# A change to a kernel

A Trainium2 kernel in raw Bass. Each change is traced through the code before it is run; then its result is given, and at the end why.

## The inputs

From the reference program:

~~~python
kernel_name = 'mk_macaron_d2_jaxref_r8_43f048'
~~~

The reference program's inputs, by name, type and shape:

~~~text
L0_attn_x: float32 [4, 512, 256]
L0_attn_Wq: float32 [256, 256]
L0_attn_bq: float32 [256]
L0_attn_Bq: float32 [16, 256]
L0_attn_Aq: float32 [256, 16]
L0_attn_Wk: float32 [256, 256]
L0_attn_bk: float32 [256]
L0_attn_Bk: float32 [16, 256]
L0_attn_Ak: float32 [256, 16]
L0_attn_Wv: float32 [256, 256]
L0_attn_bv: float32 [256]
L0_attn_Bv: float32 [16, 256]
L0_attn_Av: float32 [256, 16]
L0_attn_Wo: float32 [256, 256]
L0_attn_bo: float32 [256]
L0_attn_Bo: float32 [16, 256]
L0_attn_Ao: float32 [256, 16]
L0_ffn_W_base: float32 [256, 256]
L0_ffn_b_base: float32 [256]
L0_ffn_W_router: float32 [8, 256]
L0_ffn_A_w: float32 [8, 8, 256]
L0_ffn_B_w: float32 [8, 256, 8]
L1_attn_wq_down: float32 [256, 96]
L1_attn_q_norm_w: float32 [96]
L1_attn_wq_up: float32 [96, 2048]
L1_attn_wq_rope: float32 [96, 1024]
L1_attn_wkv_down: float32 [256, 64]
L1_attn_kv_norm_w: float32 [64]
L1_attn_wkv_up: float32 [64, 4096]
L1_attn_wk_rope: float32 [256, 64]
L1_attn_wo: float32 [2048, 256]
L1_ffn_gate_weight: float32 [32, 128, 256]
L1_ffn_up_weight: float32 [32, 128, 256]
L1_ffn_down_weight: float32 [32, 256, 128]
L1_ffn_topk_idx: int32 [2048, 4]
L1_ffn_topk_weight: float32 [2048, 4]
~~~

## The kernel

This version passes the check below. Parts that the changes do not touch are left out, as marked.

~~~python
from contextlib import ExitStack
import numpy as np
import concourse.bass as bass
from concourse import mybir
F32 = mybir.dt.float32
BF16 = mybir.dt.bfloat16
I32 = mybir.dt.int32
U32 = mybir.dt.uint32
ALU = mybir.AluOpType
ACT = mybir.ActivationFunctionType
AX = mybir.AxisListType.X
ds = bass.ds
P = 128
B, L, D = 4, 512, 256
TILES = B * L // P
TPB = L // P
KD = D // P
class Link:
    def __init__(self, eng, sem, tick=None):
        self.eng, self.sem, self.base, self.n, self.tick = eng, sem, 0, 0, tick
    def body(self, base):
        self.base, self.n = base, 0
    def __call__(self, ins):
        self.n += 1
        ins.then_inc(self.sem, 1)
        self.eng.wait_ge(self.sem, self.base + self.n)
        if self.tick is not None:
            stand(self.eng, self.tick)
def stand(eng, tick):
    eng.sem_inc(tick, 1)
# ... lines 31 to 34 left out
        link(dve.scalar_tensor_tensor(out=t, in0=y, scalar=-0.5, in1=y, op0=ALU.mult, op1=ALU.mult))
        link(dve.tensor_tensor(t, t, v, ALU.mult))
        link(dve.scalar_tensor_tensor(out=y, in0=t, scalar=1.5, in1=y, op0=ALU.add, op1=ALU.mult))
def row_scales(dve, link, r):
    for t in range(TILES):
        ins = dve.bn_aggr(r.mv[:, 2 * t:2 * t + 2], r.stats[:, 6 * t:6 * t + 6])
# ... lines 41 to 49 left out
        ins = dve.bn_stats(r.stats[:, ds(6 * t, 6)], r.x[:, ds(t * D, D)])
# ... lines 51 to 53 left out
        def sb(n, cols):
            return ctx.enter_context(nc.sbuf_tensor(n, [P, cols], F32))
# ... lines 56 to 59 left out
NBLK = 96
# ... lines 61 to 63 left out
        def sb(n, w):
            return ctx.enter_context(nc.sbuf_tensor(f"{tag}_{n}", [P, w], F32))
# ... lines 66 to 69 left out
        ins = dve.bn_aggr(sc.mv[:, 2 * j:2 * j + 2], r.stats[:, 6 * t:6 * t + 6])
# ... lines 71 to 79 left out
def split3(pool, step, src, rest, hi, mid, lo, done):
    step(pool.tensor_copy(hi, src))
    step(pool.tensor_tensor(rest, src, hi, ALU.subtract))
    step(pool.tensor_copy(mid, rest))
    pool.tensor_tensor(lo, rest, mid, ALU.subtract).then_inc(done, 1)
def scatter(pool, c, slot, rows_dram, row, done):
    pool.indirect_dma_start(out=rows_dram, out_offset=bass.IndirectOffsetOnAxis(ap=slot[:, c:c + 1], axis=0),
                            in_=row, in_offset=None).then_inc(done, 16)
H, HD, HPG = 16, 16, 4
GROUPS = B * H // HPG
def first_layer(nc, r, ident, ring, wt, wmain, wlora, iota, bias_qk, bias_v, bias_o, part_dram, slot, rows_dram,
                placed, early, middle, late, experts_in, weight, block_expert, dest, dest_in, table_dram, spare, first_loads,
                route_loads, row_loads, rest_loads):
    E, R = 8, 8
    NM = D + E + E * R
# ... lines 95 to 105 stand in the diff
    def ffn_at(i, p, step):
        for n, at, b in ((1, F1, i + 2), (2, F2, i - 1), (2, F2 - PTS, i - 2)):
            if p == at + step and 0 <= b < B:
                return n, b
        return None
# ... lines 111 to 118 stand in the diff
            out.append(("h",) + ffn_at(i, p, 7))
        if p == QT and 0 <= i + 1 < B:
            out += [("q", i + 1, k) for k in range(KD)]
        if p == AT and 0 <= i - 1 < B:
# ... lines 123 to 128 stand in the diff
        for step, js in ((2, (0, 1)), (3, (2,)), (4, (3,))):
            if ffn_at(i, p, step):
                out += [("m",) + ffn_at(i, p, step) + (j,) for j in js]
        if ffn_at(i, p, 8):
            out += [("l",) + ffn_at(i, p, 8) + (c,) for c in range(2)]
        if QK <= p < QK + 4 and 0 <= i + 1 < B:
            out.append(("qk", i + 1, p - QK))
        if QV <= p < QV + 2 and 0 <= i + 1 < B:
            out.append(("v", i + 1, p - QV))
        if p == OP and 0 <= i - 1 < B:
            out += [("p", i - 1, u) for u in range(2)]
        return out
    points = [(i, p) for i in range(-2, B + 2) for p in range(PTS)]
    t_index = {key: n for n, key in enumerate(k for i, p in points for k in turn_units(i, p))}
    w_index = {key: n for n, key in enumerate(k for i, p in points for k in main_units(i, p))}
    chain = lambda n, b: b + (B if n == 2 else 0)
    with ExitStack() as ctx:
        def sb(n, shape, dt=F32):
            return ctx.enter_context(nc.sbuf_tensor(f"a0_{n}", shape, dt))
        def ps(n, cols=512):
            return ctx.enter_context(nc.psum_tensor(f"a0_{n}", [P, cols], F32))
        def sem(n):
            return ctx.enter_context(nc.semaphore(f"a0_{n}"))
        QS = ring[:, 0:SLOT].bitcast(BF16)
        KS = ring[:, SLOT:2 * SLOT].bitcast(BF16)
        W, CHUNKS = NE * NC, NE * NC // 512
        free = 2 * SLOT
# ... lines 156 to 165 left out
        assert free <= 3 * SLOT
        zero, place = run, dest[:, 0:NC]
        lora_b, lora_a = (ring[0:16, SLOT // 2 + i * 4 * D:SLOT // 2 + (i + 1) * 4 * D] for i in range(2))
        upper, idx = ring[:, 8 * D:8 * D + P], ring[:, 8 * D + P:8 * D + P + NC].bitcast(I32)
        number = sb("number", [P, NC], I32)
        ec = lambda t: t.rearrange("p (e c) -> p e c", c=NC)
        fxT = sb("fxT", [P, TPB * D])
        top, topi, idxf = sb("top", [P, 32]), sb("topi", [P, 32], U32), sb("idxf", [P, 32])
        gap, ex, den, g1, g2 = (sb(n, [P, 4]) for n in ("gap", "ex", "den", "g1", "g2"))
        oh, G = sb("oh", [P, 32]), sb("G", [P, 32])
        hid, hidT = sb("hid", [P, TPB * E * R]), sb("hidT", [E * R + 1, L])
        xn, xT, xd = sb("xn", [P, TPB * D]), sb("xT", [P, KD * L]), sb("xd", [P, TPB * D])
        qf, rest, part = sb("qf", [P, 2 * L]), sb("rest", [P, L]), sb("part", [P, 2 * 3 * L], BF16)
# ... lines 179 to 185 stand in the diff
        psU, psS, psW = ([ps(f"ps{n}{i}") for i in range(2)] for n in "USW")
        psO, psT = ps("psO"), ps("psT")
        (dstep, pstep, ptick, u_ready, u_free, s_ready, exp_done, pv_done, o_copied, t_ready, t_free, w_ready) = (sem(n) for n in (
            "dstep", "pstep", "ptick", "u_ready", "u_free", "s_ready", "exp_done", "pv_done", "o_copied", "t_ready",
# ... lines 190 to 198 stand in the diff
                                         "scanned", "based", "absorbed", "kept", "zeroed", "rows_clear",
                                         "owned", "owner_in", "rows_in", "slots_ready", "place_ready",
                                         "table_clear", "entered"))
        ABSORB = [(k, c) for c in range(4) for k in range(KD)]
        ab_bank = lambda n: (psU + psS)[n % 4][:, 0:D]
        block = ctx.enter_context(nc.Block())
        def turned(eng, key):
            eng.wait_ge(t_ready, t_index[key] + 1)
        def emptied(eng, key):
            eng.wait_ge(t_free, t_index[key] + 1)
        def produced(eng, key):
            eng.wait_ge(w_ready, w_index[key] + 1)
# ... lines 211 to 214 left out
        live = lambda g: 0 <= g < GROUPS
        @block.tensor
        def _(pe):
            w = lambda k, c, a, b: wt[:, (k * 4 + c) * D + a:(k * 4 + c) * D + b]
            def turn(key, blocks):
                n = t_index[key]
                if n >= 1:
                    pe.wait_ge(t_free, n)
                for out, src in blocks:
                    ins = pe.transpose(out, src, ident[:, :])
                ins.then_inc(t_ready, 1)
            def open_bank(key):
                n = w_index[key]
                if n >= 2:
                    pe.wait_ge(w_free[n % 2], n // 2)
            def side(i, p):
# ... lines 231 to 238 stand in the diff
                        turn(key, [(psT[:, (2 * j + k) * P:(2 * j + k + 1) * P],
                                    fxn[:, (2 * u + j) * D + k * P:(2 * u + j) * D + (k + 1) * P]) for j in range(2) for k in range(KD)])
                    elif kind == "h":
                        _, n, b = key
                        pe.wait_ge(h_gated, chain(n, b) + 1)
                        turn(key, [(psT[0:64, j * P:(j + 1) * P], hid[:, j * 64:(j + 1) * 64]) for j in range(TPB)])
                    elif kind == "q":
                        _, b, k = key
                        pe.wait_ge(an_ready, TPB * (b + 1))
                        turn(key, [(psT[:, j * P:(j + 1) * P], xn[:, j * D + k * P:j * D + (k + 1) * P]) for j in range(TPB)])
                    elif kind == "ao":
                        _, b, k = key
                        turn(key, [(psT[:, j * P:(j + 1) * P], AO[:, j * D + k * P:j * D + (k + 1) * P]) for j in range(TPB)])
                    else:
                        pe.wait_ge(o_copied, key[1] + 1)
                        turn(key, [(psT[:, t * P:(t + 1) * P], Osb[:, t * P:(t + 1) * P]) for t in range(TPB)])
# ... lines 255 to 285 left out
                                o = k * L + (2 * u + j) * P
                                ins = pe.matmul(out[:, j * D:(j + 1) * D], xT[:, o:o + P], w(k, 2 if kind == "v" else 3, 0, D),
                                                start=(k == 0), stop=(k == KD - 1))
                    ins.then_inc(w_ready, 1)
            def maximum(g, c, qt):
                n, h, o = 16 * g + 4 * c + qt, (g % 4) * HPG + c, (g // 4 % 2) * SLOT
                if g % 2 == 0 and c == 0 and qt == 0:
                    pe.wait_ge(terms_in[g // 2 % 2], 16 * 12 * (g // 4 + 1))
                if n >= 2:
                    pe.wait_ge(u_free, n - 1)
                pe.matmul(psU[n % 2][:, :], QS[0:NT, o + h * L + qt * P:o + h * L + (qt + 1) * P],
                          KS[0:NT, o + h * L:o + (h + 1) * L], start=True, stop=True).then_inc(u_ready, 1)
# ... lines 298 to 306 stand in the diff
                          QS[0:KC, o + h * L:o + (h + 1) * L], start=True, stop=True).then_inc(s_ready, 1)
            def values(st):
                g, kt = st // 4, st % 4
                if kt == 0:
                    if g >= 1:
                        pe.wait_ge(o_copied, g)
                    if g % 4 == 0:
                        for u in range(2):
                            released(pe, ("v", g // 4, u))
                pe.wait_ge(exp_done, 4 * st + 4)
                for c in range(HPG):
                    o = ((g // 4 % 3) * TPB + kt) * H + (g % 4) * HPG + c
                    ins = pe.matmul(psO[32 * c:32 * c + 32, :], V[:, o * 32:(o + 1) * 32],
                                    Pr[:, ((kt % 2) * 4 + c) * L:((kt % 2) * 4 + c + 1) * L],
                                    start=(kt == 0), stop=(kt == TPB - 1), tile_position=(0, 32 * c),
# ... lines 322 to 342 left out
            pe.wait_ge(hid_ones, 1)
            for i, p in points:
# ... lines 345 to 350 left out
                if i == 0 and p == 0:
                    pe.wait_ge(kept, 8)
                g, kt = 4 * i + p // 8, p // 2 % 4
                for n in (2 * (p % 2), 2 * (p % 2) + 1):
                    if live(g):
                        maximum(g, kt, n)
                    if live(g - 2):
                        score(g - 2, kt, n)
                if p % 2 == 0 and live((4 * (g - 2) + kt - 1) // 4):
                    values(4 * (g - 2) + kt - 1)
                side(i, p)
        @block.scalar
# ... lines 363 to 388 stand in the diff
                        act.copy(hidT[0:64, :], psT[0:64, :]).then_inc(t_free, 1)
                    elif kind == "q":
                        act.copy(xT[:, key[2] * L:(key[2] + 1) * L], psT[:, :]).then_inc(t_free, 1)
                    else:
                        act.activation(AOT[:, key[2] * L:(key[2] + 1) * L], psT[:, :], ACT.Identity,
                                       bias=bias_v[:, key[2]:key[2] + 1], scale=1.0).then_inc(t_free, 1)
                for key in main_units(i, p):
                    kind = key[0]
                    if kind == "m":
                        _, n, b, j = key
                        act.wait_ge(main_read, TPB * chain(n, b) + j + 1)
                        act.copy(hid[:, j * 64:(j + 1) * 64], bank(key)[:, D + E:NM]).then_inc(free_of(key), 1)
                    elif kind == "qk":
                        _, b, c = key
                        produced(act, key)
                        if 4 * b + c >= 2:
                            act.wait_ge(part_ready, 4 * b + c - 1)
# ... lines 406 to 409 left out
                        act.sem_inc(qf_ready, 1)
                    elif kind == "v":
# ... lines 412 to 418 left out
                        act.copy(V[:, o:o + 2 * H * 32].rearrange("p (j c) -> p j c", c=32)[:, :, 0:HD],
# ... lines 420 to 424 left out
                if i == -2 and p == F1 + 5:
                    for q in range(CHUNKS):
                        act.wait_ge(counted, q + 1)
                        c = slice(q * 512, (q + 1) * 512)
                        act.copy(counts[:, c], psU[q % 2][:, :])
                        act.copy(cums[:, c], psS[q % 2][:, :]).then_inc(drained, 1)
            for i, p in points:
                g, kt = 4 * i + p // 8, p // 2 % 4
                for c in (2 * (p % 2), 2 * (p % 2) + 1):
                    if live(g - 2):
                        st = 4 * (g - 2) + kt
# ... lines 436 to 438 left out
                        o = ((kt % 2) * 4 + c) * L
                        act.activation(Pr[:, o:o + L], psS[c % 2][:, :], ACT.Exp).then_inc(exp_done, 1)
                if p % 8 == 0 and live(g - 3):
                    act.wait_ge(pv_done, 4 * (g - 2))
                    if g - 3 >= 1:
                        turned(act, ("o", g - 4))
                    act.copy(Osb[:, :], psO[:, :]).then_inc(o_copied, 1)
                side(i, p)
        @block.vector
        def _(dve):
# ... lines 449 to 458 left out
            def gates(n, b):
# ... lines 460 to 464 left out
                io = iota8.unsqueeze(1).to_broadcast([P, 4, E])
                for c, out in ((0, G), (1, oh)):
                    ic = v3(idxf[:, :], 8)[:, :, c:c + 1].to_broadcast([P, 4, E])
                    ins = dve.tensor_tensor(v3(out[:, :], 8), io, ic, ALU.is_equal)
                link(ins)
                for gt, out in ((g1, G), (g2, oh)):
                    gc = gt[:, :].unsqueeze(2).to_broadcast([P, 4, E])
# ... lines 472 to 477 left out
                dve.tensor_tensor(hv, hv, G[:, :].unsqueeze(2).to_broadcast([P, 32, R]), ALU.mult).then_inc(h_gated, 1)
            def normalise(g):
                turned(dve, ("o", g))
                o = psT[:, :].rearrange("p (t a c) -> p t a c", t=TPB, c=32)
                rc = rec[:, :].rearrange("p (t a) -> p t a", t=TPB)
                link(dve.reciprocal(rc, o[:, :, :, HD]))
                a = (g % 4) * HPG * HD
                ao = AO[:, :].rearrange("p (t f) -> p t f", t=TPB)[:, :, a:a + HPG * HD]
                dve.tensor_tensor(ao.rearrange("p t (a d) -> p t a d", d=HD), o[:, :, :, 0:HD],
                                  rc.unsqueeze(3).to_broadcast([P, TPB, HPG, HD]), ALU.mult).then_inc(t_free, 1)
            def first_rows(b):
# ... lines 489 to 493 left out
                else:
                    turned(dve, ("q", b - 1, KD - 1))
                    normal_rows(dve, x, b, r.mv, r.rstd, b * TPB, fxn, fn_ready)
            def one_hot():
# ... lines 498 to 500 left out
                dve.tensor_tensor(ec(hot), idxf0.unsqueeze(1).to_broadcast([P, NE, NC]),
                                  iota[:, 0:NE].unsqueeze(2).to_broadcast([P, NE, NC]), ALU.is_equal).then_inc(hot_ready, 1)
# ... lines 503 to 517 left out
            def scan():
                dve.wait_ge(drained, CHUNKS)
                dve.tensor_tensor_scan(run, one[:, 0:1].to_broadcast([P, W]), counts, 0.0, ALU.mult, ALU.add).then_inc(scanned, 1)
            def bases():
                dve.wait_ge(scanned, 1)
                dve.memset(start[:, 0:1], 0.0)
                link(dve.tensor_copy(start[:, 1:NE], ec(run)[:, 0:NE - 1, NC - 1]))
                link(dve.tensor_tensor(cnt, ec(run)[:, :, NC - 1], start, ALU.subtract))
                link(dve.tensor_scalar(cnti, cnt, float(P - 1), None, ALU.add))
                link(dve.tensor_scalar(cnti, cnti, 7, None, ALU.logical_shift_right))
                link(dve.tensor_copy(nbf, cnti))
                link(dve.tensor_tensor_scan(bend, one[:, 0:1].to_broadcast([P, NE]), nbf, 0.0, ALU.mult, ALU.add))
                link(dve.tensor_tensor(off, bend, nbf, ALU.subtract))
                dve.scalar_tensor_tensor(out=off, in0=off, scalar=float(P), in1=start, op0=ALU.mult,
                                         op1=ALU.subtract).then_inc(based, 1)
                link(dve.tensor_scalar(past, bend, iota[:, NBLK:NBLK + 1], None, ALU.is_le))
                link(dve.tensor_reduce(owners, past, AX, ALU.add))
                dve.tensor_scalar(owner, owners, float(NE - 1), None, ALU.min).then_inc(owned, 1)
# ... lines 536 to 542 stand in the diff
                       part[:, o + L:o + 2 * L], part[:, o + 2 * L:o + 3 * L], part_ready)
            def add(key, b, u):
# ... lines 545 to 552 stand in the diff
                    dve.tensor_scalar(wlora[64:65, :], wlora[64:65, :], 0.5, None, ALU.mult)
                    one_hot()
                if i == -2 and p == F1 + 7:
                    dve.wait_ge(rows_in, 16)
                    for late_batch in range(1, B):
                        row_stats(dve, r, late_batch)
                if i == -1 and p == QT:
                    absorb(0, 4)
                    first_rows(1)
                if i == -1 and QK < p <= QK + 4:
                    terms(p - QK - 1)
                if i == -1 and p == QK + 2:
                    absorb(4, 8)
                if i == -1 and p == F1 + 7:
                    scan()
                if i == -1 and p == F1 + 12:
                    dve.tensor_scalar(weight[:, :], weight[:, :], 0.5, None, ALU.mult)
                    bases()
                if i == 1 and p == 0:
                    places()
                if ffn_at(i, p, 0) and ffn_at(i, p, 0) != (1, 1):
                    n, b = ffn_at(i, p, 0)
                    if n == 2:
                        turned(dve, (("x", 1, 3, 1), ("q", 3, KD - 1), ("x", 2, 1, 1), ("x", 2, 2, 1))[b])
# ... lines 577 to 580 left out
                for step, js in ((2, (0, 1)), (3, (2,)), (4, (3,))):
                    if ffn_at(i, p, step):
                        for j in js:
                            gate_row(*ffn_at(i, p, step), j)
                if ffn_at(i, p, 5):
# ... lines 586 to 588 left out
                    dve.sem_inc(gap_ready, 1)
# ... lines 590 to 609 left out
                if 0 <= b < B:
# ... lines 611 to 614 left out
                    if p == QLN and b == 0:
                        turned(dve, ("x", 1, b, 1))
                        normal_rows(dve, x, b, r.mv, r.rstd, 0, xn, an_ready)
                    elif p == QLN:
                        turned(dve, ("x", 2, 0, 1) if b == B - 1 else ("x", 1, b, 1))
                        normal_rows(dve, x, b, sa.mv, sa.rstd, 0, xn, an_ready)
                b = i - 1
                if 0 <= b < B:
                    if p in (OA, OA + 1):
                        dve.wait_ge(biased, TPB * (b + 1))
                        add(("p", b, p - OA), b, p - OA)
                    if p == OST:
                        for u in range(2):
                            released(dve, ("p", b, u))
                        link(row_stats(dve, r, b))
                    if p == OSC:
# ... lines 631 to 636 stand in the diff
                for qt in (2 * (p % 2), 2 * (p % 2) + 1):
# ... lines 638 to 652 stand in the diff
                if part == 0:
                    pool.wait_ge(drained, CHUNKS)
                    pool.wait_ge(scanned, 1)
                    pool.wait_ge(based, 1)
                    step(pool.tensor_tensor(cums, cums, run, ALU.add))
                    step(pool.tensor_tensor(ec(cums), ec(cums), off.unsqueeze(2).to_broadcast([P, NE, NC]), ALU.add))
                elif part == 1:
                    step(pool.tensor_tensor(cums, cums, hot, ALU.mult))
                    n = W
                    while n > NC:
                        n //= 2
                        step(pool.tensor_tensor(cums[:, 0:n], cums[:, 0:n], cums[:, n:2 * n], ALU.add))
# ... lines 665 to 675 left out
            def bias(b):
                pool.wait_ge(an_ready, TPB * (b + 1))
                for j in range(TPB):
                    xj = x[:, (b * TPB + j) * D:(b * TPB + j + 1) * D]
                    pool.tensor_tensor(xj, xj, bias_o, ALU.add).then_inc(biased, 1)
                pool.wait_ge(biased, TPB * (b + 1))
            def terms(b, c):
                n, o = 4 * b + c, (c % 2) * 3 * L
                if n == 4:
                    pool.wait_ge(part_ready, 4)
                pool.wait_ge(qf_ready, n + 1)
                if n >= 2:
                    pool.wait_ge(part_saved[n % 2], 16 * (n // 2))
# ... lines 689 to 700 stand in the diff
                for n in range(lo, hi):
                    j = n // TOPK
                    pool.wait_ge(xd_ready, b * TPB + j + 1)
                    scatter(pool, b * TPB * TOPK + n, slot, rows_dram, xd[:, j * D:(j + 1) * D], placed[b % 2])
                if b < B - 1 or hi == TPB * TOPK:
# ... lines 706 to 721 stand in the diff
                        n = 22 + 21 * (i - 2)
                        entry(n + 7 * q if i > 1 else (0, 8, 15)[q], n + 7 * q + 7 if i > 1 else (8, 15, 22)[q])
                    if q == 0 and 0 <= i < B:
                        bias(i)
        @block.sync
        def _(sp):
            for dst, src in first_loads:
                sp.dma_start(dst, src).then_inc(first_in, 16)
            sp.dma_start(*row_loads).then_inc(rows_in, 16)
# ... lines 731 to 740 stand in the diff
                for n in range(lo, hi):
                    sp.dma_start(rows[:, n * w:(n + 1) * w], zero).then_inc(rows_clear, 16)
            for i in range(-2, B + 2):
                b = i + 1
                if 0 <= b < B:
                    for u in range(2):
                        for which in range(2):
                            sp.wait_ge(part_ready, 4 * b + 2 * u + which + 1)
                            sp.dma_start(part_dram[b, which, :, u * P:(u + 1) * P, :].rearrange("t p q -> p t q"),
                                         part[:, which * 3 * L:(which + 1) * 3 * L].rearrange("p (t q) -> p t q", t=3)
                                         ).then_inc(part_saved[which], 16)
                        for which in range(2):
# ... lines 753 to 755 left out
                        for dst, which, order in ((QS, 0, Q_PART), (KS, 1, K_PART)):
                            for t, c in enumerate(order):
                                o = (b % 2) * SLOT + u * SLOT // 2
                                sp.dma_start(dst[HD * t:HD * t + HD, o:o + SLOT // 2].rearrange("d (h q) -> d h q", q=L),
# ... lines 760 to 782 left out
def moe_stage(nc, tag, r, ident, weights, weights_in, slot, half_weight, block_expert, rows_dram, placed,
# ... lines 784 to 788 left out
    with ExitStack() as ctx:
        def sb(n, shape, dt=F32):
            return ctx.enter_context(nc.sbuf_tensor(f"{tag}_{n}", shape, dt))
        def ps(n):
            return [ctx.enter_context(nc.psum_tensor(f"{tag}_{n}{i}", [P, 512], F32)) for i in range(2)]
        def sem(n):
            return ctx.enter_context(nc.semaphore(f"{tag}_{n}"))
# ... lines 796 to 799 left out
        turned, xT_ready, gu_done, sg_ready, hm_ready, h_turned, hT_ready, y_done, y_copied, added = (
            sem(n) for n in ("turned", "xT_ready", "gu_done", "sg_ready", "hm_ready",
                             "h_turned", "hT_ready", "y_done", "y_copied", "added"))
        made, kept = sem("made"), sem("kept")
        block_in = [sem(f"block_in{i}") for i in range(NX)]
        saved = [sem(f"saved{i}") for i in range(NY)]
        picked = [sem(f"picked{i}") for i in range(NP)]
        block = ctx.enter_context(nc.Block())
        @block.sync
        def _(sp):
            def load(g):
                if g >= NX:
                    sp.wait_ge(turned, GRP * (g - NX + 1))
# ... lines 813 to 845 left out
        def _(act):
            for b in range(NBLK + 3):
                if b < NBLK:
                    act.wait_ge(turned, b + 1)
                    if b >= 2:
                        act.wait_ge(gu_done, b - 1)
                    act.copy(xgT[:, (b % 2) * D:(b % 2 + 1) * D], psX[b % 2][:, 0:D]).then_inc(xT_ready, 1)
# ... lines 853 to 859 left out
                if 0 <= m:
# ... lines 861 to 863 left out
                    act.copy(ys[:, (m % NY) * D:(m % NY + 1) * D], psY[m % 2][:, 0:D]).then_inc(y_copied, 1)
            if latent is not None:
                la = latent
                for h in range(H1):
                    act.wait_ge(made, h + 1)
                    o = h * P + (DR if h % 2 == 0 else 0)
                    act.copy(la.qw[:, o:o + KVR], (psX + psG)[h % 4][0:QR, 0:KVR]).then_inc(kept, 1)
                for c in range(PAIRS):
                    act.wait_ge(made, H1 + c + 1)
                    act.copy(la.vo[:, c * D:(c + 1) * D], (psX + psG)[c % 4][:, 0:D]).then_inc(kept, 1)
                act.copy(la.identb[:, :], ident[:, :])
                act.copy(la.mask[:, :], la.maskf[:, :])
# ... lines 876 to 902 left out
        def _(pe):
            pe.wait_ge(weights_in[0], weights_in[1])
            expert = {}
            for b in range(-1, NBLK + 2):
                m = b + 1
                if m < NBLK:
# ... lines 909 to 914 left out
                    for k in range(KD):
                        ins = pe.transpose(psX[m % 2][:, k * P:(k + 1) * P], xg[:, o + k * P:o + (k + 1) * P], ident[:, :])
                    ins.then_inc(turned, 1)
# ... lines 918 to 929 left out
                if 0 <= m < NBLK:
# ... lines 931 to 933 left out
                    pe.transpose(psH[m % 2][:, 0:P], hm[:, (m % 2) * P:(m % 2 + 1) * P], ident[:, :]).then_inc(h_turned, 1)
# ... lines 935 to 942 left out
            if latent is not None:
# ... lines 944 to 951 left out
                for c in range(PAIRS):
                    pe.wait_ge(kept, H1 + c - 3)
                    for e in range(2):
                        h = 2 * c + e
                        ins = pe.matmul((psX + psG)[c % 4][64 * e:64 * e + 64, 0:D], la.vup[:, h * KVR:(h + 1) * KVR],
                                        la.wo[:, h * D:(h + 1) * D], start=True, stop=True, tile_position=(0, 64 * e))
# ... lines 958 to 961 left out
class Latent:
    def __init__(self, ctx, nc):
        def sb(n, shape, dt=F32):
            return ctx.enter_context(nc.sbuf_tensor(f"la_{n}", shape, dt))
# ... lines 966 to 970 left out
        self.maskf, self.mask, self.identb = sb("maskf", [P, P]), sb("mask", [P, P], BF16), sb("identb", [P, P], BF16)
# ... lines 972 to 976 left out
def latent_stage(nc, r, ident, la, slot, rows_dram, placed, spare, reloads, experts_in):
# ... lines 978 to 1001 left out
    for S in range(STEPS):
        if S + 2 < HEADS:
            order.append(("q", S + 2))
        if side_unit(S):
            order.append(side_unit(S))
    u_index = {key: n for n, key in enumerate(order)}
    with ExitStack() as ctx:
        def sb(n, shape, dt=F32):
            return ctx.enter_context(nc.sbuf_tensor(f"a1_{n}", shape, dt))
        def sem(n):
            return ctx.enter_context(nc.semaphore(f"a1_{n}"))
        part = spare.shape[1] // 2
        piece = lambda o, w, p=P: spare[0:p, o:o + w]
        oT = {n: piece(m * L, L) for m, n in enumerate((0, 1, 4, 5, 6, 7, 8, 9))}
        oT.update({n: piece(part + m * L, L) for m, n in enumerate((2, 3))})
        o = part + 2 * L
# ... lines 1018 to 1033 left out
        psO = ctx.enter_context(nc.psum_tensor("a1_psO", [P, 512], F32))
        (dstep, pstep, u_ready, u_free, xn_ready, ss_ready, kv_ready, kn_ready, q_part, q_ready, a_done, nb_ready,
         exp_done, quotient, turned, pT_ready, v_done, o_copied, out_done, ptick, xd_ready) = (sem(n) for n in (
             "dstep", "pstep", "u_ready", "u_free", "xn_ready", "ss_ready", "kv_ready", "kn_ready", "q_part", "q_ready",
             "a_done", "nb_ready", "exp_done", "quotient", "turned", "pT_ready", "v_done", "o_copied", "out_done",
# ... lines 1039 to 1044 left out
        def _(pe):
            def unit(key):
                if u_index[key] >= 1:
                    pe.wait_ge(u_free, u_index[key])
            def side(key):
                kind, b, n = key
                unit(key)
                if kind == "x":
                    pe.wait_ge(xn_ready, TPB * (b + 1))
                    for j in range(TPB):
                        ins = pe.transpose(psU[:, j * P:(j + 1) * P], xn[:, j * D + n * P:j * D + (n + 1) * P], ident[:, :])
# ... lines 1056 to 1061 left out
                elif kind == "qT":
                    pe.wait_ge(kv_ready, b + 1)
                    for j in range(TPB):
                        ins = pe.transpose(psU[0:QR, j * P:(j + 1) * P], qn[:, j * QR:(j + 1) * QR], ident[:, :])
                elif kind == "k":
                    pe.wait_ge(kn_ready, b + 1)
                    o = 0 if n else 64
                    for j in range(TPB):
                        ins = pe.transpose(psU[:, j * P:(j + 1) * P], kn[b % 2][:, j * 192 + o:j * 192 + o + P], ident[:, :])
# ... lines 1071 to 1080 left out
            def scores(h, k):
# ... lines 1082 to 1086 left out
                for t in BANKS[k]:
                    pe.matmul(psA[:, AT[t]:AT[t] + (t + 1) * P], qh[:, t * P:(t + 1) * P], kh[:, 0:(t + 1) * P],
                              start=True, stop=False)
                    ins = pe.matmul(psA[:, AT[t] + t * P:AT[t] + (t + 1) * P], la.identb[:, :], la.mask[:, :],
                                    start=False, stop=True)
                ins.then_inc(a_done, 1)
            def turn(h):
                if h >= 1:
                    pe.wait_ge(pT_ready, h)
                for k, ts in enumerate(BANKS):
                    pe.wait_ge(quotient, NBK * h + k + 1)
                    for qt in ts:
                        for kt in range(qt + 1):
                            ins = pe.transpose(psP[:, BT[kt] + (qt - kt) * P:BT[kt] + (qt - kt + 1) * P],
                                               pr[h % 2][:, AT[qt] + kt * P:AT[qt] + (kt + 1) * P], ident[:, :])
                ins.then_inc(turned, 1)
            def values(g):
# ... lines 1104 to 1106 left out
                for t in range(TPB):
                    for e in range(2):
                        ins = pe.matmul(psO[64 * e:64 * e + 64, t * P:L], kn[g // PAIRS % 2][:, t * 192:t * 192 + KVR],
                                        prT[e][:, BT[t]:BT[t] + L - t * P], start=(t == 0), stop=(t == TPB - 1),
                                        tile_position=(0, 64 * e), skip_group_check=True)
# ... lines 1112 to 1116 left out
            pe.wait_ge(u_free, u_index[("q", 0)])
            for h in range(2):
                queries(h)
            for S in range(STEPS):
# ... lines 1121 to 1130 left out
                if 1 <= S <= HEADS:
                    turn(S - 1)
# ... lines 1133 to 1142 left out
        def _(act):
            def side(key):
                kind, b, n = key
                made(act, key)
                if kind == "x":
                    act.copy(xT[:, n * L:(n + 1) * L], psU[:, :]).then_inc(u_free, 1)
                elif kind == "d":
                    if b >= 1:
                        act.wait_ge(kn_ready, b)
                    act.copy(dn[:, 2 * n * ND:(2 * n + 2) * ND], psU[:, 0:2 * ND]).then_inc(u_free, 1)
                    act.wait_ge(u_free, u_index[key] + 1)
# ... lines 1154 to 1157 left out
                elif kind == "qT":
                    act.copy(qT[b % 2][:, :], psU[0:QR, :]).then_inc(u_free, 1)
                elif kind == "k":
                    if b >= 2:
                        act.wait_ge(a_done, NBK * H1 * (b - 1))
                    act.copy(kT[b % 2][:, n * L:(n + 1) * L], psU[:, :]).then_inc(u_free, 1)
            for key in opening[:-2]:
                side(key)
            for S in range(STEPS):
                if S < HEADS:
                    if S >= 2:
                        act.wait_ge(turned, S - 1)
# ... lines 1170 to 1176 left out
                if S >= 3 and S % 2:
# ... lines 1178 to 1181 left out
                    act.copy(oT[g % RING], psO[:, :]).then_inc(o_copied, 1)
                if 1 <= S <= HEADS:
                    h = S - 1
                    act.wait_ge(turned, h + 1)
                    if h >= 2:
                        act.wait_ge(v_done, h // 2)
                    act.copy(prT[h % 2][:, :], psP[:, 0:NS]).then_inc(pT_ready, 1)
# ... lines 1189 to 1191 left out
        def _(pool):
            step = Link(pool, pstep, ptick)
# ... lines 1194 to 1199 left out
            def rope(b):
# ... lines 1201 to 1205 left out
                step(pool.tensor_tensor(a3, x1, cs, ALU.mult))
                step(pool.tensor_tensor(b3, x2, sn, ALU.mult))
                step(pool.tensor_tensor(K3(k3, 192, 64, h), a3, b3, ALU.subtract))
                step(pool.tensor_tensor(a3, x1, sn, ALU.mult))
                step(pool.tensor_tensor(b3, x2, cs, ALU.mult))
                step(pool.tensor_tensor(K3(k3, 192, 64 + h, h), a3, b3, ALU.add))
# ... lines 1212 to 1243 left out
        def _(dve):
# ... lines 1245 to 1263 left out
            def queries(h):
                part = h % 2
# ... lines 1266 to 1268 left out
                dve.tensor_tensor(q[h % 4][:, :], psU[:, :], la.cos[:, part * L:(part + 1) * L], ALU.mult)
                o = (h // 2 % 2) * L
                for lo in (64 * part, 64 * part + 32):
                    to = lo + 32 if lo == 64 * part else lo - 32
                    ins = dve.tensor_tensor(t2[to:to + 32, o:o + L], psU[lo:lo + 32, :], la.sin[lo:lo + 32, :], ALU.mult)
                ins.then_inc(u_free, 1)
                dve.wait_ge(u_free, u_index[("q", h)] + 1)
                dve.sem_inc(q_part, 1)
            def maxima(s, k):
                dve.wait_ge(a_done, NBK * s + k + 1)
                for t in BANKS[k]:
                    ins = dve.tensor_reduce(nb[s % 2][:, t:t + 1], psA[:, AT[t]:AT[t] + (t + 1) * P], AX, ALU.max, negate=True)
                ins.then_inc(nb_ready, 1)
            def divide(s, k):
                dve.wait_ge(exp_done, NBK * s + k + 1)
                lo, hi = min(BANKS[k]), max(BANKS[k]) + 1
                step = max(hi - lo - 1, 1)
                link(dve.reciprocal(rec[s % 2][:, lo:hi:step], sums[s % 2][:, lo:hi:step]))
# ... lines 1287 to 1306 left out
            for S in range(HEADS):
                b, s = S // H1, S % H1
                maxima(S, 0)
                if S + 2 < HEADS:
                    queries(S + 2)
                for k in range(1, NBK):
                    maxima(S, k)
# ... lines 1314 to 1320 left out
                if b >= 1:
                    if s in O_AT:
# ... lines 1323 to 1325 left out
                        ins = dve.tensor_tensor(x[:, t * D:(t + 1) * D], psU[:, 0:D], x[:, t * D:(t + 1) * D],
                                                ALU.add).then_inc(u_free, 1)
                    if s == STATS_AT:
                        dve.wait_ge(u_free, u_index[("o", b - 1, TPB - 1)] + 1)
# ... lines 1330 to 1385 left out
def ffn_layout(a):
    g = lambda n: np.asarray(a["L0_ffn_" + n])
    E, R = g("A_w").shape[0:2]
# ... lines 1389 to 1412 left out
def program(nc, a, out):
# ... lines 1414 to 1417 left out
    with ExitStack() as ctx:
        def sb(n, shape, dt=F32):
            return ctx.enter_context(nc.sbuf_tensor(n, shape, dt))
        def sem(n):
            return ctx.enter_context(nc.semaphore(n))
        r = Rows(ctx, nc)
        ident, iota = sb("ident", [P, P]), sb("iota", [P, NBLK + 1])
# ... lines 1425 to 1427 left out
        experts_in, latent_in, written, dest_in = (sem(n) for n in ("experts_in", "latent_in", "written", "dest_in"))
        placed = [[sem(f"m{m}_placed{i}") for i in range(2)] for m in (1, 2)]
        half = arena.shape[1] // 6
# ... lines 1431 to 1435 left out
        with ExitStack() as c:
            fs = lambda n, shape, dt=F32: c.enter_context(nc.sbuf_tensor(n, shape, dt))
            wmain, wlora = fs("wmain", [P, a["ff_main"].shape[1]]), fs("wlora", [65, D])
            aw = fs("aw", [P, a["at_w"].shape[1]])
            bqk, bv, bo = fs("bqk", [P, 4]), fs("bv", [P, KD]), fs("bo", [P, D])
            first_layer(
                nc, r, ident, arena, aw, wmain, wlora, iota, bqk, bv, bo[:, :], part_dram, slot, rows_dram, placed[0],
                early, middle, late, experts_in, weight, block_expert, dest, dest_in, table_dram, a["c_spare"], [
                    tiles_of(0, 1), (wmain[:, :], a["ff_main"]), (wlora[64:65, :], a["ff_bias"]),
                    (wlora[0:64, :], a["ff_lora"]), (ident[:, :], a["c_ident"])],
# ... lines 1446 to 1451 left out
        moe = lambda tag, placed, loads, latent, result: moe_stage(
            nc, tag, r, ident, arena[:, :], (experts_in, 16 * loads), slot, weight, block_expert, rows_dram, placed,
            outs_dram, dest, dest_in, latent, result)
        with ExitStack() as c:
# ... lines 1456 to 1459 left out
            latent_stage(nc, r, ident, la, slot, rows_dram, placed[1], arena[:, 4 * half:], early, experts_in)
        moe("m2", placed[1], 8, None, (xv, written))
def kernel(**inputs):
# ... lines 1463 to 1468 left out
    for name, v in host.items():
        v = np.ascontiguousarray(v)
        arrays[f"in_{name}"] = v
        views[name] = nc.dram_tensor(f"in_{name}", v.shape, mybir.dt.from_np(v.dtype), kind="ExternalInput").ap()
# ... lines 1473 to 1475 left out
~~~

## The check

Each version is built for the chip and then run in the instruction-level simulator with its race detector on. The run must end, and the outputs must be finite and agree with the reference within bounds. A version can fail by a data race, a semaphore race, a deadlock, NaN or inf, wrong values, a read of memory that it has not written, or a refusal by the build. The simulator fills memory that was never written with NaN and refuses most reads of bytes that still belong to an earlier tile.

## Change 1, to the kernel above

~~~diff
--- before.py
+++ after.py
@@ -95,11 +95,12 @@
     Q_PART, K_PART = (0, 0, 1, 1, 0, 2), (0, 1, 0, 1, 2, 0)
     iota8, NREST = iota[:, 0:E], len(rest_loads(None, None))
     NT = len(Q_PART) * HD
-    KC = NT + 3
+    NR = 3 * HPG
+    KC = NT + NR
     SLOT = H * L
     PTS = 32
     x = r.x
-    MX, TO, NRM, MAXROWS = (0, 8, 16, 24), (1, 9, 17, 25), (2, 10, 18, 26), 3
+    TO, NRM, SPLIT, MX = (1, 9, 17, 25), (2, 10, 18, 26), 0, (2, 10, 18, 26)
     F1, F2 = 7, 25
     QSC, QLN, QT, QK, QV = 0, 1, 2, 3, 7
     AT, OP, OA, OST, OSC = 19, 20, 21, 23, 24
@@ -111,8 +112,6 @@
     def turn_units(i, p):
         g = 4 * i + p // 8
         out = []
-        if p in MX and 0 <= g - 1 < GROUPS:
-            out.append(("mx", g - 1))
         if ffn_at(i, p, 1):
             out += [("x",) + ffn_at(i, p, 1) + (u,) for u in range(2)]
         if ffn_at(i, p, 7):
@@ -123,6 +122,8 @@
             out += [("ao", i - 1, k) for k in range(KD)]
         if p in TO and 0 <= g - 3 < GROUPS:
             out.append(("o", g - 3))
+        if p in MX and 0 <= g - 1 < GROUPS:
+            out.append(("mx", g - 1))
         return out
     def main_units(i, p):
         out = []
@@ -179,7 +180,8 @@
         V = sb("V", [P, 3 * TPB * H * 32])
         Pr = sb("P", [P, 2 * HPG * L])
         mx = [sb(f"mx{i}", [P, 16]) for i in range(2)]
-        nm, nrest, mpart = sb("nm", [16, P]), sb("nrest", [16, P]), sb("mpart", [16, 3 * P], BF16)
+        mrest, mterm, identb = sb("mrest", [P, 16]), sb("mterm", [P, TPB * NR], BF16), sb("identb", [P, P], BF16)
+        stripes = Pr[0:3, 0:4 * L].bitcast(BF16)[:, 0:7 * L]
         Osb, AO, rec = sb("Osb", [P, L]), sb("AO", [P, TPB * D]), sb("rec", [P, 16])
         sa, s2, sd = (Scales(ctx, nc, f"a0_s{n}", TPB) for n in ("a", "2", "d"))
         AOT, fxn = xT, xn
@@ -190,9 +192,9 @@
             "t_free", "w_ready"))
         w_free = [sem(f"w_free{i}") for i in range(2)]
         (fn_ready, main_read, h_copied, gap_ready, ex_ready, h_gated, an_ready, xd_ready, o_read, biased, qf_ready, part_ready,
-         nm_ready, mpart_ready, ones_set, pads_in, max_in, hid_ones) = (sem(n) for n in (
+         mterm_ready, striped, pads_in, max_up, hid_ones) = (sem(n) for n in (
              "fn_ready", "main_read", "h_copied", "gap_ready", "ex_ready", "h_gated", "an_ready", "xd_ready", "o_read",
-             "biased", "qf_ready", "part_ready", "nm_ready", "mpart_ready", "ones_set", "pads_in", "max_in", "hid_ones"))
+             "biased", "qf_ready", "part_ready", "mterm_ready", "striped", "pads_in", "max_up", "hid_ones"))
         part_saved, terms_in = ([sem(f"{n}{i}") for i in range(2)] for n in ("part_saved", "terms_in"))
         (first_in, route_in, rest_in, v_padded, hot_ready, counted, drained, scanned, based, absorbed, kept, zeroed,
          rows_clear, owned, owner_in, rows_in, slots_ready, place_ready, table_clear, entered) = (sem(n) for n in ("first_in", "route_in", "rest_in", "v_padded", "hot_ready", "counted", "drained",
@@ -231,8 +233,12 @@
                 for key in turn_units(i, p):
                     kind = key[0]
                     if kind == "mx":
-                        pe.wait_ge(u_free, 16 * (key[1] + 1))
-                        turn(key, [(psT[0:16, 0:P], mx[key[1] % 2][:, :])])
+                        pe.wait_ge(mterm_ready, key[1] + 1)
+                        pe.wait_ge(t_free, t_index[key])
+                        for qt in range(TPB):
+                            ins = pe.matmul(psT[NT:KC, qt * P:(qt + 1) * P], mterm[:, qt * NR:(qt + 1) * NR], identb[:, :],
+                                            start=True, stop=True, tile_position=(0, NT))
+                        ins.then_inc(t_ready, 1)
                     elif kind == "x":
                         _, n, b, u = key
                         pe.wait_ge(fn_ready, TPB * chain(n, b) + 2 * u + 2)
@@ -298,9 +304,9 @@
             def score(g, kt, c):
                 n, h, o = 16 * g + 4 * kt + c, (g % 4) * HPG + c, (g // 4 % 2) * SLOT
                 if kt == 0 and c == 0:
-                    pe.wait_ge(max_in, 48 * (g + 1))
+                    pe.wait_ge(max_up, g + 1)
                     if g == 0:
-                        pe.wait_ge(pads_in, 16)
+                        pe.wait_ge(pads_in, 16 * HPG)
                 if n >= 2:
                     pe.wait_ge(exp_done, n - 1)
                 pe.matmul(psS[n % 2][:, :], KS[0:KC, o + h * L + kt * P:o + h * L + (kt + 1) * P],
@@ -363,26 +369,19 @@
         def _(act):
             for dst, src in route_loads(idx, upper, number[:, :]):
                 act.dma_start(dst, src).then_inc(route_in, 16)
-            def max_rows(g):
-                act.wait_ge(mpart_ready, g + 1)
-                o = (g // 4 % 2) * SLOT + (g % 4) * HPG * L
-                for t in range(3):
-                    act.dma_start(QS[NT + t:NT + t + 1, o:o + HPG * L], mpart[:, t * P:(t + 1) * P]).then_inc(max_in, 16)
             def side(i, p):
-                g = 4 * i + p // 8
-                if p % 8 == MAXROWS and live(g - 1):
-                    max_rows(g - 1)
                 for key in turn_units(i, p):
                     kind = key[0]
                     if kind == "o":
                         continue
                     turned(act, key)
                     if kind == "mx":
-                        if key[1] >= 1:
-                            act.wait_ge(mpart_ready, key[1])
-                        act.mul(nm[:, :], psT[0:16, 0:P], -1.0).then_inc(t_free, 1)
+                        g = key[1]
+                        o = (g // 4 % 2) * SLOT + (g % 4) * HPG * L
+                        act.copy(QS[NT:KC, o:o + HPG * L].rearrange("r (c q) -> r c q", q=L),
+                                 psT[NT:KC, :].unsqueeze(1).to_broadcast([NR, HPG, L])).then_inc(t_free, 1)
                         emptied(act, key)
-                        act.sem_inc(nm_ready, 1)
+                        act.sem_inc(max_up, 1)
                     elif kind == "x":
                         act.copy(fxT[:, key[3] * 2 * D:(key[3] + 1) * 2 * D], psT[:, :]).then_inc(t_free, 1)
                     elif kind == "h":
@@ -536,7 +535,6 @@
             def terms(c):
                 o = (c % 2) * 3 * L
                 dve.wait_ge(qf_ready, c + 1)
-                dve.wait_ge(pads_in, 16)
                 if c >= 2:
                     dve.wait_ge(part_saved[c % 2], 16 * (c // 2))
                 split3(dve, link, qf[:, (c % 2) * L:(c % 2 + 1) * L], rest[:, :], part[:, o:o + L],
@@ -545,8 +543,17 @@
                 produced(dve, key)
                 xj = x[:, (b * TPB + 2 * u) * D:(b * TPB + 2 * u + 2) * D]
                 return dve.tensor_tensor(xj, bank(key)[:, :], xj, ALU.add).then_inc(free_of(key), 1)
+            def split_maxima(g):
+                dve.wait_ge(u_free, 16 * (g + 1))
+                if g >= 1:
+                    turned(dve, ("mx", g - 1))
+                q3 = lambda t: t.rearrange("p (c q) -> p c q", q=TPB)
+                m3 = mterm[:, :].rearrange("p (q c t) -> p t c q", c=HPG, t=3)
+                split3(dve, link, q3(mx[g % 2][:, :]), q3(mrest[:, :]), m3[:, 0], m3[:, 1], m3[:, 2], mterm_ready)
             def side(i, p):
                 g = 4 * i + p // 8
+                if p % 8 == SPLIT and live(g - 1):
+                    split_maxima(g - 1)
                 if p in NRM and live(g - 3):
                     normalise(g - 3)
                 if i == -2 and p == F1 + 1:
@@ -631,6 +638,7 @@
                         batch_scales(dve, link, r, b, s2)
             dve.memset(oneb, 1.0)
             dve.memset(one, 1.0)
+            dve.tensor_copy(identb[:, :], ident[:, :])
             dve.memset(hidT[64:65, :], 1.0).then_inc(hid_ones, 1)
             for i, p in points:
                 g, kt = 4 * i + p // 8, p // 2 % 4
@@ -638,15 +646,14 @@
                     if live(g):
                         n = 16 * g + 4 * kt + qt
                         dve.wait_ge(u_ready, n + 1)
-                        if g >= 2 and kt == 0 and qt == 0:
-                            turned(dve, ("mx", g - 2))
                         dve.tensor_reduce(mx[g % 2][:, 4 * kt + qt:4 * kt + qt + 1], psU[n % 2][:, :], AX, ALU.max
                                           ).then_inc(u_free, 1)
                 side(i, p)
         @block.gpsimd
         def _(pool):
             step = Link(pool, pstep, ptick)
-            pool.memset(part[0:3, 0:L], 1.0).then_inc(ones_set, 1)
+            step(pool.memset(stripes, 0.0))
+            pool.memset(stripes[:, 3 * L:4 * L], -1.0).then_inc(striped, 1)
             step(pool.memset(V[:, :], 0.0))
             pool.memset(V[:, :].rearrange("p (n c) -> p n c", c=32)[:, :, HD:HD + 1], 1.0).then_inc(v_padded, 1)
             def route(part):
@@ -689,12 +696,6 @@
                 split3(pool, step, qf[:, (c % 2) * L:(c % 2 + 1) * L], rest[:, :], part[:, o:o + L],
                        part[:, o + L:o + 2 * L], part[:, o + 2 * L:o + 3 * L], part_ready)
                 pool.wait_ge(part_ready, n + 1)
-            def maxima(g):
-                pool.wait_ge(nm_ready, g + 1)
-                if g >= 1:
-                    pool.wait_ge(max_in, 48 * g)
-                split3(pool, step, nm[:, :], nrest[:, :], mpart[:, 0:P], mpart[:, P:2 * P], mpart[:, 2 * P:3 * P], mpart_ready)
-                pool.wait_ge(mpart_ready, g + 1)
             def rows(b, lo, hi):
                 if b == 0 and lo == 0:
                     pool.wait_ge(rows_clear, 16 * 12)
@@ -706,16 +707,12 @@
                     pool.wait_ge(placed[b % 2], 16 * (b // 2 * TPB * TOPK + hi))
             for i in range(-2, B + 2):
                 b = i + 1
-                if live(4 * i - 1):
-                    maxima(4 * i - 1)
                 if 1 <= b < B:
                     for c in range(4):
                         terms(b, c)
                 for q, lo, hi in ((0, 0, 4), (1, 4, 10), (2, 10, 16)):
                     if 0 <= i - 2 < B:
                         rows(i - 2, lo, hi)
-                    if live(4 * i + q):
-                        maxima(4 * i + q)
                     if i == 0:
                         route(q)
                     if i in (1, 2, 3):
@@ -731,10 +728,12 @@
             for dst, src in rest_loads(lora_b, lora_a):
                 sp.dma_start(dst, src).then_inc(rest_in, 16)
             sp.dma_start(table_dram.rearrange("(p n) o -> p (n o)", p=P), spare).then_inc(table_clear, 16)
-            sp.wait_ge(ones_set, 1)
-            n = KS.shape[1] // L
-            sp.dma_start(KS[NT:KC, :].rearrange("p (n q) -> p n q", q=L),
-                         part[0:3, 0:L].unsqueeze(1).to_broadcast([3, n, L])).then_inc(pads_in, 16)
+            sp.wait_ge(striped, 1)
+            n = KS.shape[1] // (HPG * L)
+            for c in range(HPG):
+                sp.dma_start(KS[NT + 3 * c:NT + 3 * c + 3, :].rearrange("r (n q) -> r n q", q=HPG * L),
+                             stripes[:, (3 - c) * L:(7 - c) * L].unsqueeze(1).to_broadcast([3, n, HPG * L])
+                             ).then_inc(pads_in, 16)
             def clear(lo, hi):
                 w = zero.shape[1]
                 rows = rows_dram.rearrange("(p j) d -> p (j d)", p=P)
~~~

### Trace

1. Hunks in order.
 - Constants: NR = 12, KC = 96 + 12 = 108; MAXROWS is dropped, SPLIT = 0, MX moves to p%8 == 2.
 - turn_units: "mx" moves to the end of the list.
 - Buffers: nm, nrest and mpart go; mrest, mterm, identb and the alias stripes (in Pr) come.
 - Semaphores: mterm_ready, striped and max_up replace nm_ready, mpart_ready, ones_set and max_in.
 - PE: "mx" becomes four matmuls into psT[96:108]; score waits max_up and pads_in 64.
 - ACT: max_rows goes; "mx" becomes a copy into QS[96:108].
 - DVE: terms loses its pads_in wait; split_maxima is added; `dve.tensor_copy(identb[:, :], ident[:, :])` is added; one turned wait goes.
 - Pool: stripes memsets replace the ones memset; maxima goes.
 - SP: four pad DMAs.

2. Does the algebra still subtract the right maximum? mx column 4c+qt is viewed as "(c q)". mterm is "(q c t)", so block qt holds 12 columns at 3c+t. The matmul gives psT[96+3c+t, qt*128+q]. ACT copies that to all four head blocks of QS. For c = 0 the KS slice is stripes[3L:7L], with -1 in its first L; for c = 3 it is stripes[0:4L], with -1 in its last L. Thus row group c is -1 only in head c's block and 0 elsewhere. KS has 16384 bf16 columns, so n = 8 groups of 2048. The sum is score minus three bf16 terms, as wanted.

3. Is each operand legal? The mx matmul has K = 128, M = 12, N = 128, both operands bf16, output at partition 96 with `tile_position=(0, NT)` = (0, 96). The Trainium skill's TensorE page says that the column tile follows the output's start partition, one of 0/32/64/96, which holds here. psT is one 2 KiB bank and the four column ranges are disjoint. Each start=True clears bits and not data, by the PSUM page, so the earlier ranges survive. The ACT copy goes from PSUM 96..107 to SBUF 96..107, bf16 out to SBUF. All legal.

4. Can stripes in Pr collide with the exponentials? stripes is Pr[0:3, 0:2048] as bf16, 7L of 8L columns. Pool clears it, waits through step, then writes -1 with `.then_inc(striped, 1)`. SP waits striped and issues four DMAs, total 64. PE waits `16 * HPG` = 64 before the first score; ACT's first Exp into Pr follows that score. The chain orders the DMA reads before the write. The pads_in wait removed from DVE terms guarded part[0:3], which is no longer the source, so that removal closes.

5. Turn order. At p = 2 the list is q(k=0), q(k=1), mx; at p = 26 it is x(u=0), x(u=1), mx; at 10 and 18 it is mx alone. PE, ACT and t_index share the function. "o" for g-3 is turned at p%8 == 1 and freed by DVE's normalise at p%8 == 2, before PE's next turn passes its t_free wait. DVE's split sits at p%8 == 0 and needs only its own u_free count and the previous mx turn.
 - First trip: mx(0) in group 1. split_maxima(0) waits u_free 16, mterm_ready becomes 1, PE waits 1, ACT raises max_up to 1, and score(0) in group 2 waits 1.
 - Middle: g = 7, u_free 128, mterm_ready 8, max_up 8.
 - Last: g = 15, u_free 256, with split and mx in group 16 (i = 4, inside the points) and score(15) in group 17. No cycle appears.

6. Reuse of mx, mrest and mterm. `turned(dve, ("mx", g - 1))` precedes the first write of split g, so PE has read mterm. mx[g%2] is rewritten in group g+2, after split g read it in group g+1 through linked steps. The removed turned wait guarded PE's old read of mx, and that reader is gone. Closed.

7. QS rows 99..107 are newly written. upper and idx lie at fp32 columns 2048 onward in all 128 partitions, so they overlap group 2's block. Rows 96..98 of the same block were written there before, in the same phase, and both inputs serve the routing at i = -2. ACT's new write comes after DVE's split and PE's mx matmul, hence behind their earlier reads. A block is reused eight groups later, and PE issues mx(g+8) after score(g); matmuls complete in program order by the TensorE page. Closed.

8. Removed blocks: the waits on max_in, mpart_ready and nm_ready leave together with their buffers. Score's max_up follows ACT's `emptied(act, key)`, so the copy has landed. The SBUF change is a shrink: 512 + 512 + 768 bytes out, 64 + 96 + 256 in.

9. identb: who writes ident, and what orders that before the copy? ident is the last of five first_loads: `sp.dma_start(dst, src).then_inc(first_in, 16)`. So it is complete only at first_in 80. The copy stands on DVE directly after `dve.memset(oneb, 1.0)` and `dve.memset(one, 1.0)`, ahead of the points loop. No wait on first_in is printed before it. Does a neighbour supply one? The memsets need no input. The printed waits for loaded data are lazy and inside side, as in `dve.wait_ge(rows_in, 16)` at i = -2, p = F1+7. first_rows, partly left out, runs only inside the loop, too late for this copy. Lines 449 to 458, at the head of the DVE body, are left out and might hold a wait; the printed lines show none.

10. Following that through: DVE has two small memsets ahead of the copy, while the DMA page gives about 2 µs of fixed cost per DMA, and ident is fifth. Without a wait, the DVE read of ident and the DMA write are unordered, and the copy would take unfilled bytes into identb. The mterm_ready and hid_ones waits order PE after the copy but say nothing about the DMA. Those bytes would then reach every mx matmul as NaN. The unordered pair is met at the very start of the kernel.

11. Weighing: layout, counts, slots and turn order all close. The one place that stays open is the early `dve.tensor_copy(identb[:, :], ident[:, :])`, with no printed first_in wait ahead of it. On the printed lines it is a DVE read racing an input DMA, certain on every schedule unless the hidden head of the DVE block waits. The forecast is a data race, with NaN as its later symptom; some chance of a pass remains through the unprinted lines.

Verdict before the run: it fails with a data race (chance of passing: 39 in 100).

### Result

The version read memory that it had not written, or went out of bounds.

~~~text
RuntimeError: Attempt to read data for sbuf tensor ident (id: 12) accessed memory that's uninitialized
~~~

## Trying a fix

Steps 9 and 10 found it. The message names sbuf tensor ident (id: 12), the source of `dve.tensor_copy(identb[:, :], ident[:, :])`. DVE must wait for all five first_loads, count 80 on first_in, directly ahead of that added line.

~~~diff
--- before.py
+++ after.py
@@ -639,4 +639,5 @@
             dve.memset(oneb, 1.0)
             dve.memset(one, 1.0)
+            dve.wait_ge(first_in, 16 * len(first_loads))
             dve.tensor_copy(identb[:, :], ident[:, :])
             dve.memset(hidT[64:65, :], 1.0).then_inc(hid_ones, 1)
~~~

SP issues the five first_loads before any wait of its own that is printed, so 80 arrives and the full count shows that ident has landed. None of these five loads depends on DVE, so no cycle arises; hid_ones only comes later. The counts and space stay as they were. What remains is a second fault hidden so far, in the stripes, the matmul at partition 96 or an unprinted alias, which the trace found closed. Chance of passing: 85 in 100.

The patched version passed the check.

The run confirms that a full `first_in` count ahead of the copy is enough in the simulator; the patched version was not run on a chip. The patch cures the fault. `dve.memset(hidT[64:65, :], 1.0)`, which needs no load, now stands behind the wait too, and with it PE's wait on `hid_ones`.

## Why change 1 failed

A DMA's data has landed only at the full semaphore count, as the Trainium skill's page on DMA says, and all five loads share `first_in`, so a lower count cannot vouch for the last. Before the change first_layer had no `identb`, and the printed lines before the points loop on DVE read no loaded tensor. By the same page's fixed cost of about 2 µs, a chip would likely also copy stale bytes, and the "mx" matmuls would use them; not run.

The trace in hindsight. Steps 9 and 10 found the line, the late load and the missing wait. Step 11 misnamed the symptom: "a data race, with NaN as its later symptom". It assumed without checking that the unordered pair would be reported as a race. Step 10 already held the answer: two small memsets ahead of the copy, and `ident` fifth in the list. The read came first in this run, on a tensor with no earlier printed writer, which the check refuses as a read of unwritten memory.

Step 10 also let NaN reach the matmuls, though the check stops at the read itself. The 39 for passing leaned on a hidden wait; the failing run shows that none held the copy back long enough.

To carry over. When a new read of a loaded constant is placed in an engine's preamble, find what orders it after that load's full count, either a wait on the same engine or a semaphore from an engine that waited; if nothing does and the read comes first in time, ahead of the load, expect an uninitialized read before a race.
